# First version of a hand-synchronised GroupNorm plus linear-attention kernel, software-pipelined over sixteen images on all five engines

A Trainium2 kernel in raw Bass, reviewed for correctness before it was run.

## The reference

~~~python
import numpy as np
import jax
import jax.numpy as jnp
def _softmax(x, axis=-1):
    return jax.nn.softmax(x, axis=axis)
def _gelu(x):
    return jax.nn.gelu(x, approximate=True)
def _silu(x):
    return jax.nn.silu(x)
def _sigmoid(x):
    return jax.nn.sigmoid(x)
def _layernorm(x, axis=-1, eps=1e-5):
    m = jnp.mean(x, axis=axis, keepdims=True)
    v = jnp.var(x, axis=axis, keepdims=True)
    return (x - m) / jnp.sqrt(v + eps)
def _scatter_add(tgt, idx, src, axis=0):
    return tgt.at[idx].add(src)
def _segment_sum(src, seg, n):
    return jax.ops.segment_sum(src, seg, n)
kernel_name = 'mk_conv_preact_d1_conv_nchw512_98533f'
def setup_inputs(seed: int = 0):
    np.random.seed(seed)
    _w = jnp.asarray
    def _rec_inputs():
        import jax
        import jax.numpy as jnp
        _gk = jax.random.key(seed)
        x = -0.000125 + 0.9999 * jax.random.normal(jax.random.fold_in(_gk, 1), (16, 512, 64, 64), jnp.float32)
        return x
    x = _rec_inputs()
    def _L0_conv_setup():
        import jax, jax.numpy as jnp
        import numpy as np
        B, C, H, W = (16, 512, 64, 64)
        D = C // 8
        key = jax.random.key(seed)
        ks = jax.random.split(key, 8)
        s = 0.02
        x = jax.random.normal(ks[0], (B, C, H, W), dtype=jnp.float32)
        Wq = jax.random.normal(ks[1], (D, C), dtype=jnp.float32) * s
        bq = jnp.zeros((D,), dtype=jnp.float32)
        Wk = jax.random.normal(ks[2], (D, C), dtype=jnp.float32) * s
        bk = jnp.zeros((D,), dtype=jnp.float32)
        Wv = jax.random.normal(ks[3], (C, C), dtype=jnp.float32) * s
        bv = jnp.zeros((C,), dtype=jnp.float32)
        gamma = jnp.full((1,), 0.5, dtype=jnp.float32)
        return {'x': x, 'Wq': Wq, 'bq': bq, 'Wk': Wk, 'bk': bk, 'Wv': Wv, 'bv': bv, 'gamma': gamma}
    _L0_conv_all = _L0_conv_setup()
    _L0_conv_in = {k: v for k, v in _L0_conv_all.items() if k in ('Wq', 'bq', 'Wk', 'bk', 'Wv', 'bv', 'gamma', )}
    del _L0_conv_all
    return {
        "x": x,
        "L0_conv_Wq": _L0_conv_in["Wq"],
        "L0_conv_bq": _L0_conv_in["bq"],
        "L0_conv_Wk": _L0_conv_in["Wk"],
        "L0_conv_bk": _L0_conv_in["bk"],
        "L0_conv_Wv": _L0_conv_in["Wv"],
        "L0_conv_bv": _L0_conv_in["bv"],
        "L0_conv_gamma": _L0_conv_in["gamma"],
    }
def reference(x, L0_conv_Wq, L0_conv_bq, L0_conv_Wk, L0_conv_bk, L0_conv_Wv, L0_conv_bv, L0_conv_gamma):
    import jax
    import jax.numpy as jnp
    def _L0_conv_ref(x, Wq, bq, Wk, bk, Wv, bv, gamma):
        import jax, jax.numpy as jnp
        import numpy as np
        B, C, H, W = (16, 512, 64, 64)
        D = C // 8
        b, c, h, w = x.shape
        n = h * w
        xf = x.reshape(b, c, n)
        q = jnp.einsum('bcn,dc->bdn', xf, Wq) + bq[None, :, None]
        k = jnp.einsum('bcn,dc->bdn', xf, Wk) + bk[None, :, None]
        v = jnp.einsum('bcn,oc->bon', xf, Wv) + bv[None, :, None]
        vk = jnp.einsum('bcn,bdn->bcd', v, k)
        out = jnp.einsum('bcd,bdn->bcn', vk, q)
        out = out.reshape(b, c, h, w)
        return gamma * out + x
    def _gn(v, G=32, eps=1e-5):
        B_, C_, H_, W_ = v.shape
        g = v.reshape(B_, G, C_ // G, H_, W_)
        m = jnp.mean(g, axis=(2, 3, 4), keepdims=True)
        s = jnp.var(g, axis=(2, 3, 4), keepdims=True)
        return ((g - m) / jnp.sqrt(s + eps)).reshape(v.shape)
    def _ln_c(v, eps=1e-6):
        m = jnp.mean(v, axis=1, keepdims=True)
        s = jnp.var(v, axis=1, keepdims=True)
        return (v - m) / jnp.sqrt(s + eps)
    def _ln_t(v, eps=1e-5):
        m = jnp.mean(v, axis=-1, keepdims=True)
        s = jnp.var(v, axis=-1, keepdims=True)
        return (v - m) / jnp.sqrt(s + eps)
    def _to_tokens(v):
        B_, C_, H_, W_ = v.shape
        return v.reshape(B_, C_, H_ * W_).transpose(0, 2, 1)
    def _from_tokens(t, like):
        B_, C_, H_, W_ = like.shape
        return t.transpose(0, 2, 1).reshape(B_, C_, H_, W_)
    x = x + _L0_conv_ref(_gn(x), L0_conv_Wq, L0_conv_bq, L0_conv_Wk, L0_conv_bk, L0_conv_Wv, L0_conv_bv, L0_conv_gamma)
    return x
_drawn_inputs = setup_inputs
def setup_inputs(seed=0):
    import zlib
    import numpy as np
    out = dict(_drawn_inputs(seed))
    spreads = {'L0_conv_bq': (0.0, 0.1), 'L0_conv_bk': (0.0, 0.1), 'L0_conv_bv': (0.0, 0.1)}
    factors = {}
    for name, (base, spread) in spreads.items():
        noise = np.random.default_rng([zlib.crc32(name.encode()), seed]).standard_normal(out[name].shape)
        drawn = base * np.exp(spread * noise) if base else spread * noise
        out[name] = jnp.asarray(drawn.astype(out[name].dtype))
    for name, factor in factors.items():
        out[name] = (out[name] * factor).astype(out[name].dtype)
    return out
~~~

## The kernel

A first version; none has passed the check yet.

The kernel normalises each image by groups, folds the normalisation into the q/k projection, and computes k·xᵀ, so that v is never formed. It then applies Wv to the small product, multiplies by q, and adds x and the normalised x. Two X buffers alternate by image: while one image is projected and transposed, the previous one gets its output units, is stored, and is replaced by the next load. Operands of two of the large products, k·xᵀ and the product with q, are split into high and low float32r halves to keep fp32 accuracy, and all ordering is by counted semaphores in a period that is unrolled at the ends and looped in the middle.

~~~python
import concourse.bass as bass
from concourse import mybir
from contextlib import ExitStack
def bass_groupnorm_linear_attention(
    nc: bass.Bass,
    x: bass.AP,
    Wq: bass.AP,
    bq: bass.AP,
    Wk: bass.AP,
    bk: bass.AP,
    Wv: bass.AP,
    bv: bass.AP,
    gamma: bass.AP,
    out: bass.AP,
):
    f32, f32r = mybir.dt.float32, mybir.dt.float32r
    ALU = mybir.AluOpType
    ACT = mybir.ActivationFunctionType
    P = 128
    IMAGES, C, HEIGHT, WIDTH = x.shape
    N = HEIGHT * WIDTH
    D = Wq.shape[0]
    CC = C // P
    TN = 512
    TILES = N // TN
    CHUNKS = TN // P
    STEPS = TILES * CHUNKS
    GROUP = C // 32
    EPS = 1e-5
    LAG = CHUNKS
    assert 2 * D == P and CC == CHUNKS and IMAGES % 2 == 0
    STEP_SUM = LAG
    STEP_J = LAG + 1
    STEP_VK = LAG + 2
    STEP_OUT = LAG + 3
    UNITS = TILES * CC
    UNITS_AT = [0] * STEPS
    left = UNITS
    for s in range(STEP_OUT, STEPS):
        UNITS_AT[s] = min(2, left)
        left -= UNITS_AT[s]
    UNITS_BEFORE = [sum(UNITS_AT[:s]) for s in range(STEPS + 1)]
    STATS_AT = {min(STEPS - 1, STEP_OUT + 7 + (5 * t) // 2): [] for t in range(TILES)}
    for t in range(TILES):
        STATS_AT[min(STEPS - 1, STEP_OUT + 7 + (5 * t) // 2)].append(t)
    RING_STATS, RING_SMALL, RING_OUT = 4, 2, UNITS
    RING = RING_STATS + RING_SMALL + RING_OUT
    x_v = x.rearrange("b (c p) h w -> b p c (h w)", p=P)
    out_v = out.rearrange("b (c p) h w -> b p c (h w)", p=P)
    ctx = ExitStack()
    with ctx:
        def sb(name, shape, dt=f32):
            return ctx.enter_context(nc.sbuf_tensor(name, shape, dt))
        def pb(name, shape, dt=f32):
            return ctx.enter_context(nc.psum_tensor(name, shape, dt))
        def sem(name):
            return ctx.enter_context(nc.semaphore(name))
        X = [sb(f"X{i}", [P, CC, N]) for i in range(2)]
        q_hl = [sb(f"q_hl{i}", [P, N], f32r) for i in range(2)]
        xT_hi = sb("xT_hi", [P, CHUNKS, C], f32r)
        xT_lo = sb("xT_lo", [P, CHUNKS, C], f32r)
        kT_hl = [sb(f"kT_hl{i}", [P, CHUNKS, P], f32r) for i in range(2)]
        k_row = sb("k_row", [P, TN])
        k_nat = k_row[D:P, :]
        bv_row = k_row[0:1, 0:C]
        W_raw = sb("W_raw", [P, CC, P])
        W_fold = [sb(f"W_fold{i}", [P, CC, P]) for i in range(2)]
        WvT = sb("WvT", [P, CC, C])
        ST = sb("ST", [P, C])
        SC = ST[:, :].rearrange("p (c j) -> p c j", j=P)
        VK_hi = sb("VK_hi", [P, C], f32r)
        VK_lo = sb("VK_lo", [P, C], f32r)
        identity = sb("identity", [P, P])
        fold_halves = sb("fold_halves", [P, P])
        group_mean = sb("group_mean", [P, P])
        ones = sb("ones", [P, P])
        bn = sb("bn", [P, CC, TILES, 6])
        mv = sb("mv", [P, CC, 2])
        dev = sb("dev", [P, CC])
        e2 = sb("e2", [P, CC])
        gvar = sb("gvar", [P, CC])
        root = sb("root", [P, CC])
        r0 = sb("r0", [P, CC])
        r1 = sb("r1", [P, CC])
        beta_mean = sb("beta_mean", [P, CC, 2])
        b_raw = sb("b_raw", [P, 1])
        gamma_col = sb("gamma_col", [P, 1])
        kmean = sb("kmean", [P, 1])
        ksum_rows = sb("ksum_rows", [P, P])
        neg_mean = [sb(f"neg_mean{i}", [P, CC]) for i in range(2)]
        scale_a = [sb(f"scale_a{i}", [P, CC]) for i in range(2)]
        scale_a1 = [sb(f"scale_a1{i}", [P, CC]) for i in range(2)]
        beta = [sb(f"beta{i}", [P, CC]) for i in range(2)]
        b_fold = [sb(f"b_fold{i}", [P, 1]) for i in range(2)]
        ksum_all = [sb(f"ksum_all{i}", [P, P]) for i in range(2)]
        Wv_nat = X[1][:, 0, 0:CC * C].rearrange("p (o c) -> p o c", c=C)
        W_nat = X[1][:, 1, 0:C]
        ps_qk = [pb(f"ps_qk{i}", [P, TN]) for i in range(2)]
        ps_xT = [pb(f"ps_xT{i}", [P, C]) for i in range(2)]
        ps_kT = pb("ps_kT", [P, TN])
        ps_S = pb("ps_S", [P, C])
        ps_ring = [pb(f"ps_ring{i}", [P, TN]) for i in range(2)]
        s_weights = sem("s_weights")
        s_x = [sem(f"s_x{t}") for t in range(TILES)]
        s_y = [sem(f"s_y{t}") for t in range(TILES)]
        s_const0 = sem("s_const0")
        s_const = sem("s_const")
        s_wt = sem("s_wt")
        s_wc = sem("s_wc")
        s_bn = sem("s_bn")
        s_stat = sem("s_stat")
        s_root = sem("s_root")
        s_fold = sem("s_fold")
        s_proj = sem("s_proj")
        s_xT = sem("s_xT")
        s_kT = sem("s_kT")
        s_S = sem("s_S")
        s_k = sem("s_k")
        s_qhi = sem("s_qhi")
        s_qlo = sem("s_qlo")
        s_kThi = sem("s_kThi")
        s_kTlo = sem("s_kTlo")
        s_xThi = sem("s_xThi")
        s_xTlo = sem("s_xTlo")
        s_sum = sem("s_sum")
        s_ring = sem("s_ring")
        s_free = sem("s_free")
        s_res = sem("s_res")
        block = ctx.enter_context(nc.Block())
        def tile_no(p, t):
            return p * TILES + t
        def step_no(p, s):
            return p * STEPS + s
        def is_int(v):
            return isinstance(v, int)
        def ring_stats(p, k):
            if is_int(p) and p == 0:
                return k
            return p * RING + (RING_STATS - RING) + k
        def ring_small(p, k):
            return ring_stats(p, (0 if is_int(p) and p == IMAGES else RING_STATS) + k)
        def ring_out(p, u):
            return ring_small(p, RING_SMALL + u)
        STAT = 11
        SMALL = 3
        def periods(eng, period):
            period(0, 0)
            with eng.Fori(0, IMAGES // 2 - 1) as it:
                period(it * 2 + 1, 1)
                period(it * 2 + 2, 0)
            period(IMAGES - 1, 1)
            period(IMAGES, 0)
        def wait_count(eng, s, value):
            if not is_int(value) or value > 0:
                eng.wait_ge(s, value)
        @block.sync
        def _(sp):
            sp.dma_start(W_nat[0:D, :], Wq).then_inc(s_weights, 16)
            sp.dma_start(W_nat[D:P, :], Wk).then_inc(s_weights, 16)
            sp.dma_start(Wv_nat, Wv.rearrange("(o p) c -> p o c", p=P)).then_inc(s_weights, 16)
            with nc.allow_non_contiguous_dma(reason="one bias per partition"):
                sp.dma_start(b_raw[0:D, :], bq.rearrange("(p a) -> p a", a=1)).then_inc(s_weights, 16)
                sp.dma_start(b_raw[D:P, :], bk.rearrange("(p a) -> p a", a=1)).then_inc(s_weights, 16)
                sp.dma_start(gamma_col[:, :], gamma.rearrange("(a n) -> a n", a=1).to_broadcast([P, 1]))\
                    .then_inc(s_weights, 16)
            sp.dma_start(bv_row, bv.rearrange("(a n) -> a n", a=1)).then_inc(s_weights, 16)
            def tile(buffer, t):
                return X[buffer][:, :, t * TN:(t + 1) * TN]
            def load(p, buffer, t):
                sp.dma_start(tile(buffer, t), x_v[p, :, :, t * TN:(t + 1) * TN]).then_inc(s_x[t], 16)
            for t in range(TILES):
                load(0, 0, t)
            sp.wait_ge(s_wc, CC + 1)
            for t in range(TILES):
                load(1, 1, t)
            def period(p, parity):
                if is_int(p) and p == 0:
                    return
                other = 1 - parity
                loads = not (is_int(p) and p >= IMAGES - 1)
                for t in range(TILES):
                    sp.wait_ge(s_free, ring_out(p, (t + 1) * CC))
                    sp.dma_start(out_v[p - 1, :, :, t * TN:(t + 1) * TN], tile(other, t)).then_inc(s_y[t], 16)
                    if loads and t >= 1:
                        sp.wait_ge(s_y[t - 1], p * 16)
                        load(p + 1, other, t - 1)
                if loads:
                    sp.wait_ge(s_y[TILES - 1], p * 16)
                    load(p + 1, other, TILES - 1)
            periods(sp, period)
            for t in range(TILES):
                sp.wait_ge(s_y[t], IMAGES * 16)
        @block.gpsimd
        def _(pool):
            nc.gpsimd.memset(identity[:, :], 0.0).then_inc(s_const0, 1)
            nc.gpsimd.memset(group_mean[:, :], 1.0 / GROUP).then_inc(s_const0, 1)
            nc.gpsimd.memset(ones[:, :], 1.0).then_inc(s_const0, 1)
            pool.wait_ge(s_const0, 3)
            nc.gpsimd.affine_select(out=identity[:, :], in_=identity[:, :], compare_op=ALU.not_equal, fill=1.0,
                                    base=0, pattern=[[-1, P]], channel_multiplier=1).then_inc(s_const, 1)
            gm = group_mean[:, :].rearrange("p (g c) -> p g c", c=GROUP)
            nc.gpsimd.affine_select(out=gm, in_=gm, compare_op=ALU.is_ge, fill=0.0, base=0,
                                    pattern=[[-GROUP, P // GROUP], [0, GROUP]], channel_multiplier=1)\
                .then_inc(s_const0, 1)
            pool.wait_ge(s_const0, 4)
            nc.gpsimd.affine_select(out=gm, in_=gm, compare_op=ALU.is_ge, fill=0.0, base=GROUP - 1,
                                    pattern=[[GROUP, P // GROUP], [0, GROUP]], channel_multiplier=-1)\
                .then_inc(s_const, 1)
            def period(p, parity):
                if is_int(p) and p == IMAGES:
                    return
                if is_int(p) and p == 0:
                    pool.wait_ge(s_wc, 1)
                pool.wait_ge(s_stat, p * STAT + 9)
                for c in range(CC):
                    nc.gpsimd.tensor_scalar(W_fold[parity][:, c, :], W_raw[:, c, :], scale_a[parity][:, c:c + 1],
                                            1.0, ALU.mult, ALU.mult).then_inc(s_fold, 1)
                pool.wait_ge(s_stat, p * STAT + 10)
                for t in range(TILES):
                    pool.wait_ge(s_proj, tile_no(p, t) + 1)
                    pool.wait_ge(s_xT, step_no(p, (t + 1) * CHUNKS))
                    for c in range(CC):
                        xs = X[parity][:, c, t * TN:(t + 1) * TN]
                        nc.gpsimd.tensor_scalar(xs, xs, scale_a1[parity][:, c:c + 1], beta[parity][:, c:c + 1],
                                                ALU.mult, ALU.add).then_inc(s_res, 1)
            periods(pool, period)
        @block.scalar
        def _(act):
            def tile_out(p, parity, t):
                n = tile_no(p, t)
                bank = ps_qk[t % 2]
                if t == 0:
                    act.wait_ge(s_stat, p * STAT + 11)
                act.wait_ge(s_proj, n + 1)
                wait_count(act, s_kT, n)
                nc.scalar.activation(k_nat, bank[D:P, :], ACT.Identity, bias=b_fold[parity][D:P, :]).then_inc(s_k, 1)
                nc.scalar.activation(q_hl[parity][0:D, t * TN:(t + 1) * TN], bank[0:D, :], ACT.Identity,
                                     bias=b_fold[parity][0:D, :]).then_inc(s_qhi, 1)
            def kT_high(p, t):
                n = tile_no(p, t)
                act.wait_ge(s_kT, n + 1)
                wait_count(act, s_S, (n - 1) * CHUNKS)
                nc.scalar.activation(kT_hl[t % 2][:, :, 0:D], ps_kT[:, 0:CHUNKS * D].rearrange("p (j d) -> p j d", d=D),
                                     ACT.Copy).then_inc(s_kThi, 1)
            def xT_high(p, s):
                g = step_no(p, s)
                act.wait_ge(s_xT, g + 1)
                wait_count(act, s_S, g - LAG + 1)
                nc.scalar.activation(xT_hi[:, s % CHUNKS, :], ps_xT[s % 2][:, :], ACT.Copy).then_inc(s_xThi, 1)
            def period(p, parity):
                tail = is_int(p) and p == IMAGES
                first = is_int(p) and p == 0
                for s in range(LAG if tail else STEPS):
                    t, j = s // CHUNKS, s % CHUNKS
                    if j == 0 and not (first and s == 0):
                        tp, tt, par = (p, t - 1, parity) if t else (p - 1, TILES - 1, 1 - parity)
                        tile_out(tp, par, tt)
                        kT_high(tp, tt)
                    if s == 0 and not tail:
                        act.wait_ge(s_free, ring_stats(p, 1) + 1)
                        nc.scalar.activation(root[:, :], gvar[:, :], ACT.Sqrt).then_inc(s_root, 1)
                    if not tail:
                        xT_high(p, s)
            periods(act, period)
        @block.tensor
        def _(pe):
            def ring(number, k, parts):
                wait_count(pe, s_free, number - 1)
                bank = ps_ring[k % 2]
                for columns, lhsT, rhs, start, stop in parts:
                    last = nc.tensor.matmul(bank[:, columns], lhsT, rhs, start=start, stop=stop)
                last.then_inc(s_ring, 1)
            pe.wait_ge(s_const, 2)
            pe.wait_ge(s_weights, 16 * 7)
            for c in range(CC):
                last = nc.tensor.transpose(ps_xT[0][:, c * P:(c + 1) * P], W_nat[:, c * P:(c + 1) * P],
                                           identity[:, :])
            last.then_inc(s_wt, 1)
            for c in range(CC):
                wait_count(pe, s_wc, c)
                for o in range(CC):
                    last = nc.tensor.transpose(ps_xT[(c + 1) % 2][:, o * P:(o + 1) * P],
                                               Wv_nat[:, o, c * P:(c + 1) * P], identity[:, :])
                last.then_inc(s_wt, 1)
            pe.wait_ge(s_wc, CC + 1)
            def project(p, parity, t, c):
                if c == 0:
                    n = tile_no(p, t)
                    wait_count(pe, s_k, n - 1)
                    wait_count(pe, s_qlo, n - 1)
                if t == 0:
                    pe.wait_ge(s_fold, p * CC + c + 1)
                mm = nc.tensor.matmul(ps_qk[t % 2][:, :], W_fold[parity][:, c, :],
                                      X[parity][:, c, t * TN:(t + 1) * TN], start=(c == 0), stop=(c == CC - 1))
                if c == CC - 1:
                    mm.then_inc(s_proj, 1)
            def transpose_x(p, parity, s):
                g = step_no(p, s)
                wait_count(pe, s_xTlo, g - 1)
                for c in range(CC):
                    last = nc.tensor.transpose(ps_xT[s % 2][:, c * P:(c + 1) * P],
                                               X[parity][:, c, s * P:(s + 1) * P], identity[:, :])
                last.then_inc(s_xT, 1)
            def transpose_k(p, t):
                n = tile_no(p, t)
                pe.wait_ge(s_k, n + 1)
                wait_count(pe, s_kTlo, n)
                for j in range(CHUNKS):
                    last = nc.tensor.transpose(ps_kT[:, j * D:(j + 1) * D], k_nat[:, j * P:(j + 1) * P],
                                               identity[D:P, D:P])
                last.then_inc(s_kT, 1)
            def x_kT(p, s):
                t, j = s // CHUNKS, s % CHUNKS
                if j == 0:
                    pe.wait_ge(s_kTlo, tile_no(p, t) + 1)
                if s == 0:
                    wait_count(pe, s_sum, (p - 1) * SMALL + 1)
                pe.wait_ge(s_xTlo, step_no(p, s) + 1)
                nc.tensor.matmul(ps_S[:, :], kT_hl[t % 2][:, j, :], xT_hi[:, j, :], start=(s == 0), stop=False)
                nc.tensor.matmul(ps_S[:, :], kT_hl[t % 2][:, j, :], xT_lo[:, j, :], start=False,
                                 stop=(s == STEPS - 1)).then_inc(s_S, 1)
            def output_unit(p, other, u):
                t, c = u // CC, u % CC
                if u == 0:
                    pe.wait_ge(s_free, ring_out(p, 0))
                    pe.wait_ge(s_qlo, p * TILES)
                q = q_hl[other][:, t * TN:(t + 1) * TN]
                everything = slice(0, TN)
                ring(ring_out(p, u), u, [(everything, VK_hi[:, c * P:(c + 1) * P], q, True, False),
                                      (everything, VK_lo[:, c * P:(c + 1) * P], q, False, True)])
            def period(p, parity):
                tail = is_int(p) and p == IMAGES
                first = is_int(p) and p == 0
                other = 1 - parity
                for s in range(STEPS):
                    t, j = s // CHUNKS, s % CHUNKS
                    if not tail:
                        if s == 0:
                            pe.wait_ge(s_stat, p * STAT + 1)
                            ring(ring_stats(p, 0), 0, [(slice(0, CC), group_mean[:, :], mv[:, :, 0], True, True)])
                        if s == 2:
                            project(p, parity, 0, 0)
                            project(p, parity, 0, 1)
                        if s >= 2:
                            project(p, parity, t, j)
                    if j == 0 and not (first and s == 0) and s < (LAG if tail else STEPS):
                        transpose_k(*((p, t - 1) if t else (p - 1, TILES - 1)))
                    if not tail:
                        transpose_x(p, parity, s)
                        if s == 0:
                            pe.wait_ge(s_stat, p * STAT + 4)
                            ring(ring_stats(p, 1), 1, [(slice(0, CC), group_mean[:, :], e2[:, :], True, True)])
                    if s == STEP_J and not first:
                        pe.wait_ge(s_sum, (p - 1) * SMALL + 1)
                        ring(ring_small(p, 0), 0, [(slice(c * P, (c + 1) * P), ST[:, c * P:(c + 1) * P],
                                                 fold_halves[:, :], True, True) for c in range(CC)])
                    if s == STEP_VK and not first:
                        pe.wait_ge(s_sum, (p - 1) * SMALL + 2)
                        ring(ring_small(p, 1), 1,
                             [(slice(0, C), SC[:, c, :], WvT[:, c, :], c == 0, False) for c in range(CC)]
                             + [(slice(0, C), ksum_all[other][0:1, :], bv_row, False, True)])
                    if not first:
                        for u in range(UNITS_BEFORE[s], UNITS_BEFORE[s + 1]):
                            output_unit(p, other, u)
                    if s < LAG and not first:
                        x_kT(p - 1, STEPS - LAG + s)
                    elif s >= LAG and not tail:
                        x_kT(p, s - LAG)
                    if not tail and s == 1:
                        pe.wait_ge(s_stat, p * STAT + 10)
                        ring(ring_stats(p, 2), 2, [(slice(0, 2), W_raw[:, c, :], beta_mean[:, c, :], c == 0, c == CC - 1)
                                                for c in range(CC)])
                        pe.wait_ge(s_stat, p * STAT + 11)
                        ring(ring_stats(p, 3), 3, [(slice(0, P), ones[D:P, :], ksum_rows[D:P, :], True, True)])
            periods(pe, period)
        @block.vector
        def _(dve):
            dve.wait_ge(s_const, 2)
            for h in range(2):
                nc.vector.tensor_tensor(fold_halves[:, h * D:(h + 1) * D], identity[:, 0:D], identity[:, D:P],
                                        ALU.add)
            dve.wait_ge(s_wt, 1)
            nc.vector.tensor_copy(W_raw[:, :, :].rearrange("p c j -> p (c j)"), ps_xT[0][:, :]).then_inc(s_wc, 1)
            for c in range(CC):
                dve.wait_ge(s_wt, c + 2)
                nc.vector.tensor_copy(WvT[:, c, :], ps_xT[(c + 1) % 2][:, :]).then_inc(s_wc, 1)
            def tile_stats(p, buffer, t):
                dve.wait_ge(s_x[t], (p + 1) * 16)
                for c in range(CC):
                    nc.vector.bn_stats(bn[:, c, t, :], X[buffer][:, c, t * TN:(t + 1) * TN]).then_inc(s_bn, 1)
            def taken(number, k):
                dve.wait_ge(s_ring, number + 1)
                return ps_ring[k % 2]
            def chain(ins, value):
                ins.then_inc(s_stat, 1)
                dve.wait_ge(s_stat, value)
            def means(p):
                dve.wait_ge(s_bn, (p + 1) * TILES * CC)
                for c in range(CC):
                    last = nc.vector.bn_aggr(mv[:, c, :], bn[:, c, :, :].rearrange("p t k -> p (t k)"))
                chain(last, p * STAT + 1)
            def variances(p, parity):
                bank = taken(ring_stats(p, 0), 0)
                nc.vector.tensor_scalar(neg_mean[parity][:, :], bank[:, 0:CC], -1.0, None, ALU.mult)\
                    .then_inc(s_free, 1)
                dve.wait_ge(s_free, ring_stats(p, 0) + 1)
                chain(nc.vector.tensor_tensor(dev[:, :], mv[:, :, 0], neg_mean[parity][:, :], ALU.add),
                      p * STAT + 2)
                chain(nc.vector.tensor_tensor(r0[:, :], dev[:, :], dev[:, :], ALU.mult), p * STAT + 3)
                nc.vector.tensor_tensor(e2[:, :], r0[:, :], mv[:, :, 1], ALU.add).then_inc(s_stat, 1)
            def scales(p, parity):
                bank = taken(ring_stats(p, 1), 1)
                nc.vector.tensor_scalar(gvar[:, :], bank[:, 0:CC], EPS, None, ALU.add).then_inc(s_free, 1)
                dve.wait_ge(s_root, p + 1)
                a, a1 = scale_a[parity][:, :], scale_a1[parity][:, :]
                chain(nc.vector.reciprocal(r0[:, :], root[:, :]), p * STAT + 5)
                chain(nc.vector.tensor_tensor(r1[:, :], r0[:, :], r0[:, :], ALU.mult), p * STAT + 6)
                chain(nc.vector.tensor_tensor(r1[:, :], r1[:, :], gvar[:, :], ALU.mult), p * STAT + 7)
                chain(nc.vector.tensor_scalar(r1[:, :], r1[:, :], -0.5, 1.5, ALU.mult, ALU.add), p * STAT + 8)
                chain(nc.vector.tensor_tensor(a, r0[:, :], r1[:, :], ALU.mult), p * STAT + 9)
                nc.vector.tensor_tensor(beta[parity][:, :], a, neg_mean[parity][:, :], ALU.mult)
                nc.vector.tensor_tensor(beta_mean[:, :, 0], a, neg_mean[parity][:, :], ALU.mult)
                nc.vector.tensor_tensor(beta_mean[:, :, 1], a, dev[:, :], ALU.mult)
                nc.vector.tensor_scalar(a1, a, 1.0, None, ALU.add).then_inc(s_stat, 1)
            def biases(p, parity):
                bank = taken(ring_stats(p, 2), 2)
                nc.vector.tensor_tensor(b_fold[parity][:, :], bank[:, 0:1], b_raw[:, :], ALU.add)
                nc.vector.tensor_tensor(kmean[:, :], bank[:, 1:2], b_raw[:, :], ALU.add).then_inc(s_free, 1)
                dve.wait_ge(s_free, ring_stats(p, 2) + 1)
                nc.vector.tensor_scalar(ksum_rows[:, :], fold_halves[:, :], kmean[:, :], float(N), ALU.mult,
                                        ALU.mult).then_inc(s_stat, 1)
                bank = taken(ring_stats(p, 3), 3)
                nc.vector.tensor_copy(ksum_all[parity][:, :], bank[:, 0:P]).then_inc(s_free, 1)
            def q_low(p, parity, t):
                q = slice(t * TN, (t + 1) * TN)
                dve.wait_ge(s_qhi, tile_no(p, t) + 1)
                nc.vector.scalar_tensor_tensor(out=q_hl[parity][D:P, q], in0=ps_qk[t % 2][0:D, :],
                                               scalar=b_fold[parity][0:D, :],
                                               in1=q_hl[parity][0:D, q].bitcast(f32),
                                               op0=ALU.add, op1=ALU.subtract).then_inc(s_qlo, 1)
            def kT_low(p, t):
                dve.wait_ge(s_kThi, tile_no(p, t) + 1)
                nc.vector.tensor_tensor(kT_hl[t % 2][:, :, D:P],
                                        ps_kT[:, 0:CHUNKS * D].rearrange("p (j d) -> p j d", d=D),
                                        kT_hl[t % 2][:, :, 0:D].bitcast(f32), ALU.subtract).then_inc(s_kTlo, 1)
            def xT_low(p, s):
                j = s % CHUNKS
                dve.wait_ge(s_xThi, step_no(p, s) + 1)
                nc.vector.tensor_tensor(xT_lo[:, j, :], ps_xT[s % 2][:, :], xT_hi[:, j, :].bitcast(f32),
                                        ALU.subtract).then_inc(s_xTlo, 1)
            def gather_sum(p):
                dve.wait_ge(s_S, p * STEPS)
                nc.vector.tensor_copy(ST[:, :], ps_S[:, :]).then_inc(s_sum, 1)
            def normalise_sum(p, other):
                bank = taken(ring_small(p, 0), 0)
                for c in range(CC):
                    last = nc.vector.scalar_tensor_tensor(out=SC[:, c, :], in0=ksum_all[other][:, :],
                                                          scalar=neg_mean[other][:, c:c + 1],
                                                          in1=bank[:, c * P:(c + 1) * P],
                                                          op0=ALU.mult, op1=ALU.add)
                last.then_inc(s_free, 1)
                dve.wait_ge(s_free, ring_small(p, 0) + 1)
                for c in range(CC):
                    last = nc.vector.tensor_scalar(SC[:, c, :], SC[:, c, :], scale_a[other][:, c:c + 1], None,
                                                   ALU.mult)
                last.then_inc(s_sum, 1)
            def split_vk(p):
                bank = taken(ring_small(p, 1), 1)
                nc.vector.tensor_scalar(VK_hi[:, :], bank[:, :], gamma_col[:, :], None, ALU.mult)\
                    .then_inc(s_sum, 1)
                dve.wait_ge(s_sum, p * SMALL)
                nc.vector.scalar_tensor_tensor(out=VK_lo[:, :], in0=bank[:, :], scalar=gamma_col[:, :],
                                               in1=VK_hi[:, :].bitcast(f32), op0=ALU.mult, op1=ALU.subtract)\
                    .then_inc(s_free, 1)
            def result(p, other, u):
                t, c = u // CC, u % CC
                bank = taken(ring_out(p, u), u)
                dve.wait_ge(s_res, ((p - 1) * TILES + t) * CC + c + 1)
                y = X[other][:, c, t * TN:(t + 1) * TN]
                nc.vector.tensor_tensor(y, bank[:, :], y, ALU.add).then_inc(s_free, 1)
            def period(p, parity):
                tail = is_int(p) and p == IMAGES
                first = is_int(p) and p == 0
                last = is_int(p) and p == IMAGES - 1
                other = 1 - parity
                for s in range(STEPS):
                    t, j = s // CHUNKS, s % CHUNKS
                    if s == 0:
                        if not tail:
                            means(p)
                        if not first:
                            q_low(p - 1, other, TILES - 1)
                        if not tail:
                            variances(p, parity)
                        if not first:
                            kT_low(p - 1, TILES - 1)
                        if not tail:
                            scales(p, parity)
                    elif j == 0 and not tail:
                        q_low(p, parity, t - 1)
                        kT_low(p, t - 1)
                    if not first:
                        if s == STEP_SUM:
                            gather_sum(p)
                        if s == STEP_J:
                            normalise_sum(p, other)
                        if s == STEP_VK:
                            split_vk(p)
                        for u in range(UNITS_BEFORE[s], UNITS_BEFORE[s + 1]):
                            result(p, other, u)
                    if not tail:
                        xT_low(p, s)
                        if s == 1:
                            biases(p, parity)
                        if not last:
                            for tt in STATS_AT.get(s, []):
                                tile_stats(p + 1, other, tt)
            dve.wait_ge(s_weights, 16 * 7)
            for t in range(TILES):
                tile_stats(0, 0, t)
            periods(dve, period)
_INS = ['x', 'L0_conv_Wq', 'L0_conv_bq', 'L0_conv_Wk', 'L0_conv_bk', 'L0_conv_Wv', 'L0_conv_bv', 'L0_conv_gamma']
def kernel(**inputs):
    import numpy as _np
    import concourse.bacc as _bacc
    from concourse import mybir as _mybir
    from concourse.bass_utils import run_bass_kernel_spmd as _run
    nc = _bacc.Bacc("TRN2", target_bir_lowering=False, num_devices=1)
    arrays, args = {}, []
    for name in _INS:
        a = _np.ascontiguousarray(inputs[name])
        arrays[f"in_{name}_dram"] = a
        args.append(nc.dram_tensor(f"in_{name}_dram", a.shape, _mybir.dt.from_np(a.dtype), kind="ExternalInput").ap())
    shape, dtype = inputs['x'].shape, _mybir.dt.from_np(_np.dtype('float32'))
    args.append(nc.dram_tensor("out_0_dram", shape, dtype, kind="ExternalOutput").ap())
    bass_groupnorm_linear_attention(nc, *args)
    r = _run(nc, [arrays], core_ids=[0])
    return r.results[0]["out_0_dram"]
~~~

## The check

The check is the build for the chip, then a run in the instruction-level simulator with its race detector on. The run must end, and the outputs must be finite and agree with the reference within bounds. The ways it can end:

A. it passes
B. a data race: two accesses to the same memory (SBUF, PSUM or DRAM) that nothing orders, a PSUM bank conflict among them
C. a semaphore race: a wait that different increments can meet, or an increment or clear that is not ordered with a wait and can change what the wait sees
D. deadlock or hang: instructions wait on each other for ever, whether the build finds the cycle, the simulator stops, or the run times out
E. NaN or inf turns up in an output or on the way
F. wrong values: finite, but they differ from the reference by more than the check allows
G. a read of memory that was never written or still holds another tile's data, or an access out of bounds
H. the build refuses the kernel: no space, an operand or instruction that the hardware rules do not allow, or a check of the builder such as low-precision accumulation
I. the chip stops the program with an error

## The review, before the run

**Algebra.** `SC = (S + neg_mean·ksum)·a`, multiplied by WvT, plus `ksum·bv`, equals the reference `vk`. `fold_halves` sums the hi and lo rows and duplicates the result for the two halves of `q_hl`. `scale_a1 = a + 1` with `beta` gives x + gn(x). One Newton step repairs the Sqrt and reciprocal. The numerics look safe.

**Space.** The large tensors take 211,200 B per partition and the small ones about 700 B, against about 208 KiB. This is tight but fits. PSUM uses 2+2+1+1+2 = 8 banks.

**Ring.** Period 0 uses numbers 0–3. Period 1 starts at 38−34 = 4, with small parts 8–9 and outputs 10–41; period 2 starts at 42. Period 15 ends at 573 and the tail starts at 574. `wait_count(pe, s_free, number - 1)` frees the bank used two entries earlier. DVE increments `s_free` once per entry, in order.

**Counts.** `s_stat` gets 11 increments per image, `s_sum` 3, `s_bn` 32, `s_S` 32 and `s_res` 32. All match their waits. `s_weights` has seven DMAs, and both of its waits ask for the full 112.

**PSUM reuse.** `ps_qk` waits on `s_k` and `s_qlo` at n−1. `ps_xT` waits on `s_xTlo` at g−1. `ps_kT` waits on `s_kTlo`. `ps_S` restarts only after `gather_sum`. ACT and DVE take turns on each bank through `s_qhi`, `s_kThi` and `s_xThi`.

**SBUF reuse.** `xT_hi` waits on `s_S` at g−3 and `kT_hl` at (n−1)·4. Pool's in-place residual waits on `s_proj` and `s_xT`. A store waits on `s_free`, and the reload waits on `s_y`. Dependent DVE statistics go through `chain` or a wait on `s_bn`, `s_free` or `s_root`.

**Deadlock.** At step 0 of a later period the order is: means, ring 0, `transpose_k`, `kT_high`, `kT_low`, ring 1, Sqrt, `scales`. No cycle appears. `tile_stats` for tile t runs at step 14+5t//2. The results needed for its reload are done by step 10+2t, or by step 22 for tile 7.

**Reads.** Each PSUM region is fully written before it is read. `bv_row` is on partition 0 of `k_row`, clear of `k_nat` on partitions 64–127. No Vector instruction has SBUF inputs in different quadrants.

**DMA semaphores.** `s_y[t]` is safe. Each store is waited for before the next store on that semaphore, except the last two, and the final wait is for the total of 256.

`s_x[t]` is sound from image 2 on. `load(p + 1, …)` follows a store of results that DVE could produce only after its earlier wait on the same semaphore.

The start is different. SP issues `load(0, 0, t)` for eight tiles, waits only for `sp.wait_ge(s_wc, CC + 1)`, and then issues `load(1, 1, t)` on the same `s_x[t]`. `s_wc` reaches 5 from the weight copies. On DVE these come before `tile_stats(0, 0, t)`, and neither they nor PE's setup waits on any `s_x`. So nothing says image 0 has landed when the image 1 loads go out.

Image 0 is 8 MiB, over 20 µs of transfer, while the weights need only small transposes, so both loads of a tile can be in flight. `dve.wait_ge(s_x[t], (p + 1) * 16)` with p = 0 asks for 16, and increments of either DMA can supply them. The Trainium skill's DMA page says completion is not FIFO per issuing engine, and that two in-flight DMAs sharing a semaphore make an intermediate count ambiguous. The buffers differ, so the bytes would probably be right in simulated order, but the wait does not identify image 0.

This is the place that deserves the least trust. It passes only if the detector treats DMAs of one queue as completing in order. Waiting for `s_x[t]` ≥ 16 on SP before `load(1, 1, t)` would close it.

Chances: A 25%, B 8%, C 52%, D 3%, E 1%, F 3%, G 1%, H 6%, I 1%.

Forecast: C

## The result

The version failed with a semaphore race.

~~~text
SemaphoreRace: SP (I-68) increments semaphore 101:s_x0 from 16 to 32 and is not ordered after DVE (I-3953)'s wait for it >= 16, which can be met by SP (I-59) (incremented it to 16) and also by this update: on hardware the wait may pass after either.
~~~

## The repair

A later version passed the same check. Against the failing version:

~~~diff
--- before.py
+++ after.py
@@ -101,7 +101,7 @@
         ps_S = pb("ps_S", [P, C])
         ps_ring = [pb(f"ps_ring{i}", [P, TN]) for i in range(2)]
         s_weights = sem("s_weights")
-        s_x = [sem(f"s_x{t}") for t in range(TILES)]
+        s_x = [[sem(f"s_x{i}_{t}") for t in range(TILES)] for i in range(2)]
         s_y = [sem(f"s_y{t}") for t in range(TILES)]
         s_const0 = sem("s_const0")
         s_const = sem("s_const")
@@ -167,7 +167,8 @@
             def tile(buffer, t):
                 return X[buffer][:, :, t * TN:(t + 1) * TN]
             def load(p, buffer, t):
-                sp.dma_start(tile(buffer, t), x_v[p, :, :, t * TN:(t + 1) * TN]).then_inc(s_x[t], 16)
+                sp.dma_start(tile(buffer, t), x_v[p, :, :, t * TN:(t + 1) * TN])\
+                    .then_inc(s_x[buffer][t], 16)
             for t in range(TILES):
                 load(0, 0, t)
             sp.wait_ge(s_wc, CC + 1)
@@ -385,7 +386,7 @@
                 dve.wait_ge(s_wt, c + 2)
                 nc.vector.tensor_copy(WvT[:, c, :], ps_xT[(c + 1) % 2][:, :]).then_inc(s_wc, 1)
             def tile_stats(p, buffer, t):
-                dve.wait_ge(s_x[t], (p + 1) * 16)
+                dve.wait_ge(s_x[buffer][t], (p - buffer + 2) * 8)
                 for c in range(CC):
                     nc.vector.bn_stats(bn[:, c, t, :], X[buffer][:, c, t * TN:(t + 1) * TN]).then_inc(s_bn, 1)
             def taken(number, k):
~~~

## Why

**The lines.** One semaphore per tile position serves both X buffers: `s_x = [sem(f"s_x{t}") for t in range(TILES)]`. Every load of tile t adds 16 to it, whichever buffer it fills. The reader is `dve.wait_ge(s_x[t], (p + 1) * 16)` in `tile_stats`.

**The instructions.** On SP the prologue issues eight calls of `load(0, 0, t)`, then `sp.wait_ge(s_wc, CC + 1)`, then `load(1, 1, t)`. The message's numbers fit this. I-59 to I-66 are the eight loads of image 0, I-67 is the wait, and I-68 is the load of tile 0 of image 1. I-59 takes `s_x0` to 16 and I-68 takes it to 32. On DVE the only wait for exactly 16 on that semaphore is in `tile_stats(0, 0, 0)`, where (0 + 1) · 16 = 16. That is I-3953.

**Why nothing orders them.** The only wait between the two groups of loads is on `s_wc`. It protects the weights staged in `X[1]` (`Wv_nat`, `W_nat`) until they have been transposed and copied out. DVE makes those five increments of `s_wc` before it reaches `tile_stats(0, 0, t)`, and neither its copies nor PE's transposes wait on any `s_x`. So once `s_wc` is 5, SP may issue image 1's load of tile 0 while DVE has not yet passed its wait for image 0's. A wait for 16 can then be met after either update, as the message says. The code has the same pattern for all eight tiles; the run names only `s_x0`.

**Later loads were already ordered.** In period p, `load(p + 1, other, t)` comes after a wait on `s_y[t]` for a store. That store waited on `s_free` for the output units of its tile. DVE makes those increments after its earlier `tile_stats` wait on the same `s_x[t]`. Only the two prologue groups overlap.

**The repair.** The semaphore becomes `s_x[buffer][t]`, the load increments the one of its own buffer, and DVE waits for `(p - buffer + 2) * 8`. That is 16 for image 0 in buffer 0 and image 1 in buffer 1, then 32 for images 2 and 3, and so on. All three hunks are needed together, and the diff contains nothing else.

Image 1's load no longer touches the semaphore that image 0's wait reads. The next update of `s_x[0][0]` is image 2's load, which follows image 0's output units, its store and the wait on `s_y[0]`, all after DVE's wait. Buffer 1 follows the same chain one period later. This cures the ambiguity: each wait now counts only loads into the buffer it is about to read. The later version passed the check.

**Not settled.** The run does not show DVE reading missing bytes; it shows that the wait cannot tell the two loads apart. A single SP wait for `s_x[t]` ≥ 16 before each `load(1, 1, t)` was not run. It would make a passed wait imply that image 0's tile had landed.

## On a chip

It could do harm on a chip. The Trainium skill's DMA page says that a DMA's 16 increments come from engines that finish independently, and that two DMAs in flight on one semaphore can fill a count before the first has landed. Here image 1's load of a tile is queued behind seven other tile loads, so some engines would have to run far ahead before `bn_stats` read part of `X[0]` too early; how likely that is, nothing shown measures.

## The review in hindsight

The review named the fault and its letter. The deciding step was to split the life of `s_x[t]` into steady state and start. It traced the later loads back through a store of DVE's results to an earlier DVE wait, then saw that the start has only `sp.wait_ge(s_wc, CC + 1)`, which says nothing about image 0. The message names the two loads of tile 0 and DVE's wait for 16 on `s_x0`.

Two statements went further than the evidence. "Waiting for `s_x[t]` ≥ 16 on SP before `load(1, 1, t)` would close it" was not run. By the code it would make image 0's data safe. "It passes only if the detector treats DMAs of one queue as completing in order" tied the outcome to completion order. The message gives the counts as 16 and then 32 and says that either update can meet the wait; it does not say how DMAs of one queue are treated.

## What to carry to other kernels

In a double-buffered kernel, check the prologue separately from the loop. Steady-state loads may be held back by a reuse chain that the first fill of the second buffer lacks. For each DMA semaphore, ask whether the next increment can be issued before the previous wait has passed. If it can, give each buffer in flight its own semaphore, recompute the wait value per buffer, and ask the same question again of each new semaphore.
